# Reordering the preparation block across ScalarE, GpSimd, VectorE and TensorE (query-weight fold, its high/low split, small loads), and shifting the output-weight low split by one slot

A Trainium2 kernel in raw Bass, reviewed for correctness before it was run.

## The reference

~~~python
import numpy as np
import jax
import jax.numpy as jnp
def _softmax(x, axis=-1):
    return jax.nn.softmax(x, axis=axis)
def _gelu(x):
    return jax.nn.gelu(x, approximate=True)
def _silu(x):
    return jax.nn.silu(x)
def _sigmoid(x):
    return jax.nn.sigmoid(x)
def _layernorm(x, axis=-1, eps=1e-05):
    m = jnp.mean(x, axis=axis, keepdims=True)
    v = jnp.var(x, axis=axis, keepdims=True)
    return (x - m) / jnp.sqrt(v + eps)
def _scatter_add(tgt, idx, src, axis=0):
    return tgt.at[idx].add(src)
def _segment_sum(src, seg, n):
    return jax.ops.segment_sum(src, seg, n)
kernel_name = 'mk_xattn_ffn_d1_seqx_r8_d1c038'
def setup_inputs(seed: int=0):
    np.random.seed(seed)
    _w = jnp.asarray
    def _rec_inputs():
        import jax
        import jax.numpy as jnp
        _rk = jax.random.key(seed)
        x = -0.0003929 + 0.9999 * jax.random.normal(jax.random.fold_in(_rk, 1), (8, 256, 256), jnp.float32)
        _lenS = 256 - jax.random.randint(jax.random.fold_in(_rk, 7), (8,), 0, max(1, 256 // 4) + 1, jnp.int32)
        _lenS2 = 1601 - jax.random.randint(jax.random.fold_in(_rk, 8), (8,), 0, max(1, 1601 // 4) + 1, jnp.int32)
        _ctx_2048P = jax.random.normal(jax.random.fold_in(_rk, 11), (8, 16, 256), jnp.float32)
        _ctx_2048c = jax.random.dirichlet(jax.random.fold_in(_rk, 511), 0.3 * jnp.ones((16,), jnp.float32), (8, 1601))
        _ctx_2048t = jnp.einsum('bsk,bkd->bsd', _ctx_2048c, _ctx_2048P)
        _ctx_2048t = _ctx_2048t * jax.lax.rsqrt(jnp.mean(jnp.square(_ctx_2048t)) + 1e-12) * 0.953939
        ctx_2048 = -1.39393e-06 + 0.999914 * (_ctx_2048t + 0.3 * jax.random.normal(jax.random.fold_in(_rk, 611), (8, 1601, 256), jnp.float32))
        itok_BxS_0_1023 = jax.random.randint(jax.random.fold_in(_rk, 12), (8, 256), 0, 128, jnp.int32)
        return (x, ctx_2048, itok_BxS_0_1023)
    x, ctx_2048, itok_BxS_0_1023 = _rec_inputs()
    def _L0_xattn_setup():
        import jax, jax.numpy as jnp
        import numpy as np
        B, Lq, Lk = (2, 512, 128)
        Q_DIM, KV_DIM = (256, 256)
        H, HD = (16, 128)
        KVC, QC, R = (64, 96, 64)
        LOOKBACK = 8
        NEG = -1e+30
        def _rope(x, L):
            half = x.shape[-1] // 2
            inv_freq = 1.0 / 10000.0 ** (jnp.arange(half, dtype=jnp.float32) / half)
            ang = jnp.arange(L, dtype=jnp.float32)[:, None] * inv_freq
            cos, sin = (jnp.cos(ang), jnp.sin(ang))
            x1, x2 = (x[..., :half], x[..., half:])
            return jnp.concatenate([x1 * cos - x2 * sin, x1 * sin + x2 * cos], axis=-1)
        key = jax.random.key(seed)
        ks = jax.random.split(key, 11)
        def w(k, shape, fan_in):
            return jax.random.normal(k, shape, jnp.float32) / np.sqrt(fan_in).astype(np.float32)
        return {'q': jax.random.normal(ks[0], (B, Lq, Q_DIM), jnp.float32), 'kv': jax.random.normal(ks[1], (B, Lk, KV_DIM), jnp.float32), 'seg_id': jnp.sort(jax.random.randint(ks[2], (B, Lq), 0, Lk), axis=-1), 'W_kvc': w(ks[3], (KV_DIM, KVC), KV_DIM), 'W_dq': w(ks[4], (Q_DIM, QC), Q_DIM), 'W_uq': w(ks[5], (QC, H * HD), QC), 'W_qr': w(ks[6], (QC, H * R), QC), 'W_uk': w(ks[7], (KVC, H * HD), KVC), 'W_kr': w(ks[8], (KVC, R), KVC), 'W_uv': w(ks[9], (KVC, H * HD), KVC), 'W_o': w(ks[10], (H * HD, Q_DIM), H * HD)}
    _L0_xattn_all = _L0_xattn_setup()
    _L0_xattn_in = {k: v for k, v in _L0_xattn_all.items() if k in ('W_kvc', 'W_dq', 'W_uq', 'W_qr', 'W_uk', 'W_kr', 'W_uv', 'W_o')}
    del _L0_xattn_all
    def _L0_ffn_setup():
        import jax, jax.numpy as jnp
        import numpy as np
        N, S, D = (8, 256, 256)
        O = 256
        E = 8
        K = 2
        key = jax.random.key(seed)
        ks = jax.random.split(key, 5)
        scale_in = 1.0 / np.sqrt(D)
        x = jax.random.normal(ks[0], (N, S, D), dtype=jnp.float32)
        gate_w = jax.random.uniform(ks[1], (D, E), dtype=jnp.float32, minval=-scale_in, maxval=scale_in)
        gate_b = jax.random.uniform(ks[2], (E,), dtype=jnp.float32, minval=-scale_in, maxval=scale_in)
        expert_w = jax.random.uniform(ks[3], (E, D, O), dtype=jnp.float32, minval=-scale_in, maxval=scale_in)
        expert_b = jax.random.uniform(ks[4], (E, O), dtype=jnp.float32, minval=-scale_in, maxval=scale_in)
        return {'x': x, 'gate_w': gate_w, 'gate_b': gate_b, 'expert_w': expert_w, 'expert_b': expert_b}
    _L0_ffn_all = _L0_ffn_setup()
    _L0_ffn_in = {k: v for k, v in _L0_ffn_all.items() if k in ('gate_w', 'gate_b', 'expert_w', 'expert_b')}
    del _L0_ffn_all
    return {'x': x, 'ctx_2048': ctx_2048, 'itok_BxS_0_1023': itok_BxS_0_1023, 'L0_xattn_W_kvc': _L0_xattn_in['W_kvc'], 'L0_xattn_W_dq': _L0_xattn_in['W_dq'], 'L0_xattn_W_uq': _L0_xattn_in['W_uq'], 'L0_xattn_W_qr': _L0_xattn_in['W_qr'], 'L0_xattn_W_uk': _L0_xattn_in['W_uk'], 'L0_xattn_W_kr': _L0_xattn_in['W_kr'], 'L0_xattn_W_uv': _L0_xattn_in['W_uv'], 'L0_xattn_W_o': _L0_xattn_in['W_o'], 'L0_ffn_gate_w': _L0_ffn_in['gate_w'], 'L0_ffn_gate_b': _L0_ffn_in['gate_b'], 'L0_ffn_expert_w': _L0_ffn_in['expert_w'], 'L0_ffn_expert_b': _L0_ffn_in['expert_b']}
def reference(x, ctx_2048, itok_BxS_0_1023, L0_xattn_W_kvc, L0_xattn_W_dq, L0_xattn_W_uq, L0_xattn_W_qr, L0_xattn_W_uk, L0_xattn_W_kr, L0_xattn_W_uv, L0_xattn_W_o, L0_ffn_gate_w, L0_ffn_gate_b, L0_ffn_expert_w, L0_ffn_expert_b):
    import jax
    import jax.numpy as jnp
    def _L0_xattn_ref(q, kv, seg_id, W_kvc, W_dq, W_uq, W_qr, W_uk, W_kr, W_uv, W_o):
        import jax, jax.numpy as jnp
        import numpy as np
        B, Lq, Lk = (2, 512, 128)
        Q_DIM, KV_DIM = (256, 256)
        H, HD = (16, 128)
        KVC, QC, R = (64, 96, 64)
        LOOKBACK = 8
        NEG = -1e+30
        def _rope(x, L):
            half = x.shape[-1] // 2
            inv_freq = 1.0 / 10000.0 ** (jnp.arange(half, dtype=jnp.float32) / half)
            ang = jnp.arange(L, dtype=jnp.float32)[:, None] * inv_freq
            cos, sin = (jnp.cos(ang), jnp.sin(ang))
            x1, x2 = (x[..., :half], x[..., half:])
            return jnp.concatenate([x1 * cos - x2 * sin, x1 * sin + x2 * cos], axis=-1)
        b, lq, _ = q.shape
        lk = kv.shape[1]
        kv_c = kv @ W_kvc
        q_c = q @ W_dq
        q_nope = (q_c @ W_uq).reshape(b, lq, H, HD).transpose(0, 2, 1, 3)
        q_rope = (q_c @ W_qr).reshape(b, lq, H, R).transpose(0, 2, 1, 3)
        k_nope = (kv_c @ W_uk).reshape(b, lk, H, HD)
        v = (kv_c @ W_uv).reshape(b, lk, H, HD)
        k_rope = kv_c @ W_kr
        q_rope = _rope(q_rope, lq)
        k_rope = _rope(k_rope, lk)
        scale = 1.0 / np.sqrt(HD + R).astype(np.float32)
        scores = (jnp.einsum('bhqd,bkhd->bhqk', q_nope, k_nope) + jnp.einsum('bhqr,bkr->bhqk', q_rope, k_rope)) * scale
        k_ids = jnp.arange(lk)[None, None, :]
        qs = seg_id[:, :, None]
        good = (k_ids <= qs) & (k_ids >= qs - LOOKBACK)
        scores = jnp.where(good[:, None, :, :], scores, NEG)
        attn = jax.nn.softmax(scores, axis=-1)
        out = jnp.einsum('bhqk,bkhd->bqhd', attn, v).reshape(b, lq, H * HD)
        return out @ W_o
    def _L0_ffn_ref(x, gate_w, gate_b, expert_w, expert_b):
        import jax, jax.numpy as jnp
        import numpy as np
        N, S, D = (8, 256, 256)
        O = 256
        E = 8
        K = 2
        gate_logits = jnp.einsum('nsd,de->nse', x, gate_w) + gate_b
        _, top_idx = jax.lax.top_k(gate_logits, K)
        all_out = jax.nn.relu(jnp.einsum('nsd,edo->nseo', x, expert_w) + expert_b)
        sel = jnp.take_along_axis(all_out, top_idx[..., None], axis=2)
        return sel.mean(axis=2)
    x = x + _L0_xattn_ref(_layernorm(x, axis=-1), ctx_2048, itok_BxS_0_1023, L0_xattn_W_kvc, L0_xattn_W_dq, L0_xattn_W_uq, L0_xattn_W_qr, L0_xattn_W_uk, L0_xattn_W_kr, L0_xattn_W_uv, L0_xattn_W_o)
    x = x + _L0_ffn_ref(_layernorm(x, axis=-1), L0_ffn_gate_w, L0_ffn_gate_b, L0_ffn_expert_w, L0_ffn_expert_b)
    return x
_drawn_inputs = setup_inputs
def setup_inputs(seed=0):
    import zlib
    import numpy as np
    out = dict(_drawn_inputs(seed))
    spreads = {}
    factors = {'L0_ffn_expert_b': 3.963}
    for name, (base, spread) in spreads.items():
        noise = np.random.default_rng([zlib.crc32(name.encode()), seed]).standard_normal(out[name].shape)
        drawn = base * np.exp(spread * noise) if base else spread * noise
        out[name] = jnp.asarray(drawn.astype(out[name].dtype))
    for name, factor in factors.items():
        out[name] = (out[name] * factor).astype(out[name].dtype)
    return out
~~~

## The kernel before

This version passed the check below.

Parts that the change does not touch are left out, as marked.

~~~python
from contextlib import ExitStack
import numpy as np
import concourse.bass as bass
from concourse import mybir
F32 = mybir.dt.float32
F32R = mybir.dt.float32r
BF16 = mybir.dt.bfloat16
I32 = mybir.dt.int32
ALU = mybir.AluOpType
ACT = mybir.ActivationFunctionType
AX = mybir.AxisListType
P = 128
B, L, D = 8, 256, 256
LK = 1601
H, HD = 16, 128
KVC, QC, R = 64, 96, 64
LOOKBACK = 8
NE, O = 8, 256
EPS = 1e-5
NEG = -1e30
SCALE = float(np.float32(1.0) / np.sqrt(HD + R).astype(np.float32))
DC = D // P
TPB = L // P
TILES = B * TPB
HG = 4
GPT = H // HG
GROUPS = TILES * GPT
SLOTS = TPB * GPT
PAIRS = H // 2
KCH = -(-LK // P)
BIG = 3e38
def kernel_program(nc, x, ctx_t, itok, w_kvc, w_dq, w_uq_t, w_qr, w_uk_t, w_kr, w_uv_t, w_o,
                   gate_w, gate_b, expert_w, expert_b, rope, w_kvc_t, out):
    with ExitStack() as ctx:
        def sb(name, shape, dt=F32):
            return ctx.enter_context(nc.sbuf_tensor(name, shape, dt))
        def sem(name):
            return ctx.enter_context(nc.semaphore(name))
        psum = ctx.enter_context(nc.psum_tensor("psum", [P, 8 * 512], F32))
# ... lines 40 to 46 left out
        wg_hi, wg_lo = sb("wg_hi", [P, DC, NE], F32R), sb("wg_lo", [P, DC, NE], F32R)
        gate_bias = sb("gate_bias", [P, NE])
        bias3 = sb("bias3", [3, NE * O], BF16)
        ones3 = sb("ones3", [3, P], BF16)
        ident = sb("ident", [P, P])
        kidx = sb("kidx", [P, P])
        ropeq = sb("ropeq", [P, TPB, 2, R])
        wcat = sb("wcat", [P, DC, P])
        wkvc = wcat[:, :, 0:KVC]
        wkr = sb("wkr", [KVC, R])
        kcat = sb("kcat", [P, B, P])
        kT_all = sb("kT_all", [P, B, P])
        seg_i = sb("seg_i", [P, TILES], I32)
# ... lines 60 to 65 left out
        def S(name):
            if name not in block_sems:
                block_sems[name] = sem(name)
            return block_sems[name]
        qc_hi = [sb(f"qc_hi{i}", [QC, P], F32R) for i in range(2)]
        qc_lo = [sb(f"qc_lo{i}", [QC, P], F32R) for i in range(2)]
        seg_t = sb("seg_t", [P, 2])
        x2 = [sb(f"x2_{i}", [P, D]) for i in range(2)]
# ... lines 74 to 83 left out
        def tmp(name, shape, dt=F32):
            return prep_only.enter_context(nc.sbuf_tensor(name, shape, dt))
        ctxT = tmp("ctxT", [P, DC, B, P])
        wkvcT = tmp("wkvcT", [KVC, D])
        wdq = tmp("wdq", [P, DC, QC])
        wuqT = tmp("wuqT", [P, H, QC])
        wukT = tmp("wukT", [P, H, KVC])
        wqr = tmp("wqr", [QC, H, R])
        ropek = tmp("ropek", [P, 2, R])
        ka, kb = tmp("ka", [P, B // 2, R]), tmp("kb", [P, B // 2, R])
# ... lines 94 to 98 left out
        rstd_all = tmp("rstd_all", [P, TILES])
        eb = tmp("eb", [16, P])
        eb_r = tmp("eb_r", [16, 2, P])
        eb3 = tmp("eb3", [16, 3, P], BF16)
# ... lines 103 to 132 left out
        def _(act):
            act.dma_start(wkvcT[:], w_kvc_t).then_inc(S("ld_kv"), 16)
            act.dma_start(wkr[:], w_kr).then_inc(S("ld_kv"), 16)
            act.dma_start(wkvc, w_kvc.rearrange("(c p) n -> p c n", p=P)).then_inc(S("ld_kv"), 16)
            act.dma_start(wdq[:], w_dq.rearrange("(c p) n -> p c n", p=P)).then_inc(S("ld_wdq"), 16)
            act.dma_start(wuqT[:], w_uq_t.rearrange("(h p) n -> p h n", p=P)).then_inc(S("ld_wuq"), 16)
            act.dma_start(wqr[:], w_qr.rearrange("c (h r) -> c h r", r=R)).then_inc(S("ld_wqr"), 16)
            act.wait_ge(S("ones_set"), 3)
            act.copy(table_probe[:], ones_col[:]).then_inc(S("table_loaded"), 1)
            def copy_xT(i):
                act.wait_ge(S("xT_mm"), i + 1)
                if i > 1:
                    act.wait_ge(S("qc_mm"), i - 1)
                for c in range(DC):
                    act.copy(xnT[i % 2][:, c, :], bank[6 + c]).then_inc(S("xT_sb"), 1)
            def copy_qc(i):
                act.wait_ge(S("qc_mm"), i + 1)
                act.copy(qc_all[:, 512 * i:512 * i + 512], bank[2 + i % 2][0:QC, :]).then_inc(S("qc_sb"), 1)
            copy_xT(0)
            copy_xT(1)
            copy_qc(0)
            copy_xT(2)
            copy_qc(1)
            act.wait_ge(S("kT_mm"), 1)
            for i in range(2):
                act.copy(kT_all[:, 4 * i:4 * i + 4, :],
                         bank[i].rearrange("p (b k) -> p b k", b=4)).then_inc(S("kT_sb"), 1)
            act.wait_ge(S("fold_q_mm"), 1)
            for i in range(2):
                act.copy(wq_hi[:, 8 * i:8 * i + 8, 0:KVC],
                         bank[4 + i][0:QC, :].rearrange("p (h n) -> p h n", h=8)).then_inc(S("wq_hi_done"), 1)
            copy_xT(3)
            act.wait_ge(S("ld_wqr"), 16)
            act.copy(wq_hi[:, :, KVC:P], wqr[:]).then_inc(S("wq_hi_done"), 1)
            copy_qc(2)
            copy_qc(3)
        @prep.gpsimd
        def _(pool):
            pool.memset(half_neg[:], -0.5).then_inc(S("half_set"), 1)
            pool.memset(ident[:], 0.0).then_inc(S("ident_zero"), 1)
            pool.iota(kidx_i[:], [[1, P]], base=0, channel_multiplier=0).then_inc(S("iota_done"), 1)
            pool.wait_ge(S("ident_zero"), 1)
            pool.affine_select(out=ident[:], in_=ident[:], compare_op=ALU.not_equal, fill=1.0, base=0,
                               pattern=[[-1, P]], channel_multiplier=1).then_inc(S("ident_done"), 1)
            pool.memset(ones_col[:], 1.0).then_inc(S("ones_set"), 1)
            pool.memset(ones3[:], 1.0).then_inc(S("ones_set"), 1)
            pool.memset(ones8[:], 1.0).then_inc(S("ones_set"), 1)
            pool.memset(v_hi[:].bitcast(F32), 0.0).then_inc(S("v_zero"), 1)
            pool.memset(v_lo[:].bitcast(F32), 0.0).then_inc(S("v_zero"), 1)
            pool.dma_start(ropek[:], rope[0:P, :].rearrange("p (a n) -> p a n", a=2)).then_inc(S("ld_rope"), 16)
            pool.dma_start(seg_i[:], itok).then_inc(S("ld_seg"), 16)
            pool.dma_start(eb[:], expert_b.rearrange("e (a n) -> (e a) n", n=P)).then_inc(S("ld_eb_wg"), 16)
            pool.dma_start(wg[:], gate_w.rearrange("(c p) n -> p c n", p=P)).then_inc(S("ld_eb_wg"), 16)
            pool.dma_start(gate_bias[:], gate_b.partition_broadcast(P)).then_inc(S("ld_gate_bias"), 16)
            pool.wait_ge(S("half_set"), 1)
            for i in range(4):
                pool.wait_ge(S("veps_done"), i + 1)
                t = slice(4 * i, 4 * i + 4)
                pool.tensor_tensor(rstd_all[:, t], veps_all[:, t], half_neg[:, t], ALU.pow).then_inc(S("rstd_done"), 1)
            pool.wait_ge(S("wq_hi_done"), 3)
            pool.tensor_tensor(wq_lo[:, :, KVC:P], wqr[:], wq_hi[:, :, KVC:P].bitcast(F32), ALU.subtract).then_inc(S("wq_lo_done"), 1)
        @prep.vector
        def _(dve):
            def norm_stats(i):
                dve.wait_ge(S(f"ld_x{i}"), 16)
                for t in range(4 * i, 4 * i + 4):
                    dve.bn_stats(st_all[:, t, :], x_all[:, t, :]).then_inc(S("st_done"), 1)
                dve.wait_ge(S("st_done"), 4 * i + 4)
                for t in range(4 * i, 4 * i + 4):
                    dve.bn_aggr(mv_all[:, t, :], st_all[:, t, :]).then_inc(S("mv_done"), 1)
                dve.wait_ge(S("mv_done"), 4 * i + 4)
                dve.tensor_scalar(veps_all[:, 4 * i:4 * i + 4], mv_all[:, 4 * i:4 * i + 4, 1], EPS, None,
                                  ALU.add).then_inc(S("veps_done"), 1)
            def norm_apply(i):
                dve.wait_ge(S("rstd_done"), i + 1)
                if i > 1:
                    dve.wait_ge(S("xT_mm"), i - 1)
                for t in range(4 * i, 4 * i + 4):
                    dve.tensor_scalar(xn[i % 2][:, t % 4, :], x_all[:, t, :], mv_all[:, t, 0:1], rstd_all[:, t:t + 1],
                                      ALU.subtract, ALU.mult).then_inc(S("xn_done"), 1)
            norm_stats(0)
            norm_apply(0)
            norm_stats(1)
            dve.wait_ge(S("wkk_mm"), 1)
            dve.tensor_copy(wcat[:, :, KVC:P], bank[4][:, 0:DC * R].rearrange("p (c n) -> p c n", c=DC)).then_inc(S("wkk_sb"), 1)
            dve.wait_ge(S("ld_seg"), 16)
            dve.tensor_copy(seg[:, :, 0], seg_i[:]).then_inc(S("seg_f"), 1)
            dve.wait_ge(S("seg_f"), 1)
            dve.tensor_scalar(seg[:, :, 1], seg[:, :, 0], float(-LOOKBACK), None, ALU.add).then_inc(S("seg_f"), 1)
            dve.tensor_scalar(in_lo[:], seg[:, :, 0], 0.0, None, ALU.is_ge).then_inc(S("seg_f"), 1)
            dve.wait_ge(S("seg_f"), 3)
            dve.scalar_tensor_tensor(out=in_both[:], in0=seg[:, :, 0], scalar=float(P - 1), in1=in_lo[:],
                                     op0=ALU.is_le, op1=ALU.mult).then_inc(S("seg_f"), 1)
            dve.wait_ge(S("seg_f"), 4)
            dve.tensor_reduce(row_ok[:], in_both[:], AX.X, ALU.min).then_inc(S("row_ok_done"), 1)
            dve.wait_ge(S("iota_done"), 1)
            dve.tensor_copy(kidx[:], kidx_i[:]).then_inc(S("kidx_done"), 1)
            norm_apply(1)
            norm_stats(2)
            dve.wait_ge(S("ld_rope"), 16)
            for i in range(2):
                dve.wait_ge(S("k_mm"), i + 1)
                bs = slice(4 * i, 4 * i + 4)
                rows = bank[i].rearrange("p (b n) -> p b n", b=4)
                dve.tensor_copy(kcat[:, bs, 0:KVC], rows[:, :, 0:KVC]).then_inc(S("kcat_done"), 1)
                kr = rows[:, :, KVC:P]
                cos = ropek[:, 0:1, :].to_broadcast([P, 4, R])
                sin = ropek[:, 1:2, :].to_broadcast([P, 4, R]).rearrange("p b (a n) -> p b a n", a=2)
                if i > 0:
                    dve.wait_ge(S("kcat_done"), 2)
                dve.tensor_tensor(ka[:], kr, cos, ALU.mult).then_inc(S("kparts"), 1)
                dve.tensor_tensor(kb[:].rearrange("p b (a n) -> p b a n", a=2),
                                  kr.rearrange("p b (a n) -> p b a n", a=2)[:, :, ::-1, :], sin, ALU.mult
                                  ).then_inc(S("kparts"), 1)
                dve.wait_ge(S("kparts"), 2 * i + 2)
                dve.tensor_tensor(kcat[:, bs, KVC:P], ka[:], kb[:], ALU.add).then_inc(S("kcat_done"), 1)
            norm_apply(2)
            dve.wait_ge(S("ok_mm"), 1)
            dve.tensor_scalar(flag[:], bank[5][0:1, 0:1], float(P), None, ALU.is_ge).then_inc(S("flag_done"), 1)
            norm_stats(3)
            dve.wait_ge(S("ld_eb_wg"), 32)
            dve.tensor_copy(wg_hi[:], wg[:]).then_inc(S("wg_done"), 1)
            dve.tensor_copy(eb3[:, 0, :], eb[:]).then_inc(S("eb_step"), 1)
            dve.wait_ge(S("wg_done"), 1)
            dve.tensor_tensor(wg_lo[:], wg[:], wg_hi[:].bitcast(F32), ALU.subtract).then_inc(S("wg_done"), 1)
            for r in range(2):
                dve.wait_ge(S("eb_step"), 2 * r + 1)
                src = eb[:] if r == 0 else eb_r[:, 0, :]
                dve.tensor_tensor(eb_r[:, r, :], src, eb3[:, r, :], ALU.subtract).then_inc(S("eb_step"), 1)
                dve.wait_ge(S("eb_step"), 2 * r + 2)
                dve.tensor_copy(eb3[:, r + 1, :], eb_r[:, r, :]).then_inc(S("eb_step"), 1)
            norm_apply(3)
            for i in range(2):
                dve.wait_ge(S("wq_hi_done"), i + 1)
                dve.tensor_tensor(wq_lo[:, 8 * i:8 * i + 8, 0:KVC],
                                  bank[4 + i][0:QC, :].rearrange("p (h n) -> p h n", h=8),
                                  wq_hi[:, 8 * i:8 * i + 8, 0:KVC].bitcast(F32), ALU.subtract).then_inc(S("wq_lo_done"), 1)
        @prep.tensor
        def _(pe):
            pe.wait_ge(S("ident_done"), 1)
            pe.wait_ge(S("ld_wdq"), 16)
            def xT(i):
                pe.wait_ge(S("xn_done"), 4 * i + 4)
                if i > 0:
                    pe.wait_ge(S("xT_sb"), DC * i)
                for t in range(4):
                    for c in range(DC):
                        mm = pe.transpose(bank[6 + c][:, P * t:P * t + P], xn[i % 2][:, t, P * c:P * c + P], ident[:])
                mm.then_inc(S("xT_mm"), 1)
            def q_latent(i):
                pe.wait_ge(S("xT_sb"), DC * (i + 1))
                if i > 1:
                    pe.wait_ge(S("qc_sb"), i - 1)
                for c in range(DC):
                    mm = pe.matmul(bank[2 + i % 2][0:QC, :], wdq[:, c, :], xnT[i % 2][:, c, :], start=(c == 0), stop=(c == DC - 1))
                mm.then_inc(S("qc_mm"), 1)
            xT(0)
            pe.wait_ge(S("ld_kv"), 48)
            for c in range(DC):
                mm = pe.matmul(bank[4][:, R * c:R * c + R], wkvcT[:, P * c:P * c + P], wkr[:], start=True, stop=True)
            mm.then_inc(S("wkk_mm"), 1)
            pe.wait_ge(S("ld_ctx"), 16 * DC)
            pe.wait_ge(S("wkk_sb"), 1)
            for b in range(B):
                for c in range(DC):
                    mm = pe.matmul(bank[b // 4][:, P * (b % 4):P * (b % 4) + P], ctxT[:, c, b, :], wcat[:, c, :],
                                   start=(c == 0), stop=(c == DC - 1))
                if b % 4 == 3:
                    mm.then_inc(S("k_mm"), 1)
            xT(1)
            q_latent(0)
            pe.wait_ge(S("row_ok_done"), 1)
            pe.wait_ge(S("ones_set"), 3)
            pe.matmul(bank[5][0:1, 0:1], row_ok[:], ones_col[:], start=True, stop=True).then_inc(S("ok_mm"), 1)
            xT(2)
            q_latent(1)
            pe.wait_ge(S("kcat_done"), 4)
            for b in range(B):
                mm = pe.transpose(bank[b // 4][:, P * (b % 4):P * (b % 4) + P], kcat[:, b, :], ident[:])
            mm.then_inc(S("kT_mm"), 1)
            pe.wait_ge(S("ld_wuq"), 32)
            pe.wait_ge(S("wkk_sb"), 1)
            pe.wait_ge(S("flag_done"), 1)
            for h in range(H):
                mm = pe.matmul(bank[4 + h // 8][0:QC, KVC * (h % 8):KVC * (h % 8) + KVC], wuqT[:, h, :], wukT[:, h, :],
                               start=True, stop=True)
            mm.then_inc(S("fold_q_mm"), 1)
            xT(3)
            q_latent(2)
            q_latent(3)
        prep_only.close()
        general_mem = ExitStack()
        def gb(name, shape, dt=F32):
            return general_mem.enter_context(nc.sbuf_tensor(name, shape, dt))
        LP = KCH * P
        ctx_l = gb("ctx_l", [P, DC, LP])
        kcat_l, kT_l = gb("kcat_l", [P, KCH, P]), gb("kT_l", [P, LP])
        rope_l = gb("rope_l", [P, KCH, 2, R])
        kidx_l, mask_l, le_l = gb("kidx_l", [P, LP]), gb("mask_l", [P, LP]), gb("le_l", [P, LP])
        sc_l = gb("sc_l", [P, LP])
        kvT_l = sc_l[0:KVC, :]
        pT_l = le_l[:, :].rearrange("p (k n) -> p k n", k=KCH)
        q_l, q_h, qT_h = gb("q_l", [P, H, P]), gb("q_h", [P, P]), gb("qT_h", [P, P])
        ra_l, rb_l = gb("ra_l", [P, 8, R]), gb("rb_l", [P, 8, R])
        mx_l, sum_l, rec_l = gb("mx_l", [P, 1]), gb("sum_l", [P, 1]), gb("rec_l", [P, 1])
        o_l = gb("o_l", [P, H * KVC])
        oT_hi_l, oT_lo_l = gb("oT_hi_l", [P, PAIRS, P], F32R), gb("oT_lo_l", [P, PAIRS, P], F32R)
        general_mem.close()
        q_sb = [sb(f"q_sb{i}", [P, HG, P]) for i in range(2)]
# ... lines 342 to 357 left out
        B_Q, B_E, B_QT, B_PT, _, _, B_Y, B_X = bank
        B_S = psum[:, 4 * 512:6 * 512].rearrange("p (h a n) -> p h a n", h=HG, a=2)
        B_O = B_X
# ... lines 361 to 373 left out
        def at_least(eng, name, n):
            if not isinstance(n, int) or n > 0:
                eng.wait_ge(m[name], n)
        def live(i, end):
            return not isinstance(i, int) or 0 <= i < end
        fold_bank = [B_E, B_Y]
        def fold_o(pe, n):
# ... lines 381 to 390 left out
        def wo_high(act, n):
            act.wait_ge(m["fold_o_mm"], n + 1)
            act.copy(wo_hi[:, 2 * n:2 * n + 2, :], fold_bank[n % 2].rearrange("p (q n) -> p q n", q=2)).then_inc(m["wo_hi_done"], 1)
        def wo_low(dve, n):
            dve.wait_ge(m["wo_hi_done"], n + 1)
            dve.tensor_tensor(wo_lo[:, 2 * n:2 * n + 2, :], fold_bank[n % 2].rearrange("p (q n) -> p q n", q=2),
                              wo_hi[:, 2 * n:2 * n + 2, :].bitcast(F32), ALU.subtract).then_inc(m["wo_lo_done"], 1)
        def expert_piece(n):
            return n % DC, slice(512 * (n // DC), 512 * (n // DC) + 512)
        def we_high(act, n):
            c, cols = expert_piece(n)
            if n == 0:
                act.wait_ge(S("ld_we"), 16)
            act.copy(we_hi[:, c, cols], we_raw[:, c, cols]).then_inc(m["we_hi_done"], 1)
        def we_low(pool, n):
            c, cols = expert_piece(n)
            pool.wait_ge(m["we_hi_done"], n + 1)
            pool.tensor_tensor(we_lo[:, c, cols], we_raw[:, c, cols], we_hi[:, c, cols].bitcast(F32), ALU.subtract
                               ).then_inc(m["we_lo_done"], 1)
        FOLD_SLOTS = (-3, -1)
        FOLDS, EXPERT_PIECES = PAIRS // 2, DC * NE // 2
        def piece_of(i, count):
            return isinstance(i, int) and 0 <= i < count
        main = ctx.enter_context(nc.Block())
        def walk(eng, slot):
# ... lines 416 to 426 left out
        PIECES = [(512 * n, min(512, LP - 512 * n)) for n in range(4)]
        SEEN = [(at, min(n, LK - at)) for at, n in PIECES]
        CHUNKS = [(c, min(P, LK - P * c)) for c in range(KCH)]
# ... lines 430 to 456 left out
        def general_pe(pe):
# ... lines 458 to 481 left out
            def tile(b, j, t):
# ... lines 483 to 490 left out
                with pe.Fori(0, H) as h:
                    n = H * t + h + 1
                    pe.wait_ge(m["g_qh"], n)
                    pe.transpose(bank[4][:, 0:P], q_h[:], ident[:]).then_inc(m["g_qhT_mm"], 1)
                    pe.wait_ge(m["g_qhT_sb"], n)
                    for i, (at, w) in enumerate(SEEN):
# ... lines 497 to 533 left out
        def general_act(act):
# ... lines 535 to 538 left out
            def batch(b):
                act.wait_ge(m["g_kvT_mm"], b + 1)
                for n, (at, w) in enumerate(PIECES):
                    act.copy(kvT_l[:, at:at + w], bank[n][0:KVC, 0:w]).then_inc(m["g_kvT_sb"], 1)
                act.wait_ge(m["g_kT_mm"], b + 1)
                for n, (at, w) in enumerate(PIECES):
                    act.copy(kT_l[:, at:at + w], bank[n][:, 0:w]).then_inc(m["g_kT_sb"], 1)
            def tile(b, j, t):
                with act.Fori(0, H) as h:
                    n = H * t + h + 1
                    act.wait_ge(m["g_qhT_mm"], n)
                    act.copy(qT_h[:], bank[4][:, 0:P]).then_inc(m["g_qhT_sb"], 1)
                    act.wait_ge(m["g_shifted"], n)
                    act.activation(sc_l[:, 0:LK], sc_l[:, 0:LK], ACT.Exp, accum_out=sum_l[:]).then_inc(m["g_exp"], 1)
                    act.wait_ge(m["g_pT_mm"], n)
                    for k, w in CHUNKS:
                        act.copy(pT_l[0:w, k, :], bank[4 + k // 4][0:w, P * (k % 4):P * (k % 4) + P]).then_inc(m["g_pT_sb"], 1)
                act.wait_ge(m["g_oT_mm"], t + 1)
                for n in range(2):
                    act.copy(oT_hi_l[:, 4 * n:4 * n + 4, :], bank[4 + n][:, :].rearrange("p (q n) -> p q n", q=4)
                             ).then_inc(m["g_oT_hi"], 1)
                act.wait_ge(m["g_xT_mm"], t + 1)
                act.copy(xT_hi[0][:], B_X[:, 0:D].rearrange("p (c n) -> p c n", c=DC)).then_inc(m["g_xT_hi"], 1)
                act.wait_ge(m["g_gates"], t + 1)
                act.wait_ge(m["g_e_mm"], t + 1)
# ... lines 564 to 578 left out
        def general_dve(dve, carry_wait, top_two):
# ... lines 580 to 607 left out
            def tile(b, j, t):
# ... lines 609 to 618 left out
                dve.wait_ge(m["g_qc"], 2 * t + 1)
                dve.tensor_tensor(qc_lo[0][:], q, qc_hi[0][:].bitcast(F32), ALU.subtract).then_inc(m["g_qc"], 1)
                dve.wait_ge(m["g_q_mm"], t + 1)
                cos = ropeq[:, j, 0:1, :].to_broadcast([P, HG, R])
# ... lines 623 to 648 left out
                for n in range(2):
                    dve.wait_ge(m["g_oT_hi"], 2 * (t + 1))
                    dve.tensor_tensor(oT_lo_l[:, 4 * n:4 * n + 4, :], bank[4 + n][:, :].rearrange("p (q n) -> p q n", q=4),
                                      oT_hi_l[:, 4 * n:4 * n + 4, :].bitcast(F32), ALU.subtract).then_inc(m["g_oT_lo"], 1)
                dve.wait_ge(m["g_y_mm"], t + 1)
                dve.tensor_tensor(x2[0][:], B_Y[:, 0:D], x_all[:, bass.ds(t, 1), :].rearrange("p a d -> p (a d)"),
# ... lines 655 to 662 left out
                dve.wait_ge(m["g_rstd"], t + 1)
                dve.tensor_scalar(x2n[:], x2[0][:], mv2[:, 0:1], rstd2[:], ALU.subtract, ALU.mult).then_inc(m["g_x2n"], 1)
                dve.wait_ge(m["g_xT_hi"], t + 1)
                dve.tensor_tensor(xT_lo[0][:], B_X[:, 0:D].rearrange("p (c n) -> p c n", c=DC), xT_hi[0][:].bitcast(F32),
                                  ALU.subtract).then_inc(m["g_xT_lo"], 1)
                dve.wait_ge(m["g_gate_mm"], t + 1)
                top_two("g_topk", 6 * t)
# ... lines 670 to 680 left out
        def _(pe):
            def slot(b, k):
                i, g, t = SLOTS * b + k, k % GPT, TPB * b + k // GPT
                r = k % 2
                if live(i + 1, GROUPS):
# ... lines 686 to 691 left out
                    mm3(pe, B_Q[:, :], qc_hi[j1][:], qc_lo[j1][:], wq_hi[:, hs, :].rearrange("p h n -> p (h n)"),
                        wq_lo[:, hs, :].rearrange("p h n -> p (h n)")).then_inc(m["q_done"], 1)
                if live(i, GROUPS):
                    if k % SLOTS == 0:
# ... lines 696 to 788 left out
        def _(act):
            def slot(b, k):
# ... lines 791 to 800 left out
                if live(i - 1, GROUPS):
                    at_least(act, "pT_done", i)
                    at_least(act, "pv_done", i - 2)
                    act.copy(pT_hi[1 - r][:], B_PT[:, :].rearrange("p (h n) -> p h n", h=HG)).then_inc(m["pT_hi_done"], 1)
                if live(i + 1, GROUPS):
                    at_least(act, "qT_done", i + 2)
                    at_least(act, "s_done", i)
                    act.copy(qT_hi[1 - r][:], B_QT[:, :].rearrange("p (h n) -> p h n", h=HG)).then_inc(m["qT_hi_done"], 1)
                if g == 3 and live(t - 1, TILES):
                    j = (k // GPT - 1) % 2
                    at_least(act, "xT_done", t)
                    at_least(act, "e_done", GPT * (t - 2))
                    act.copy(xT_hi[j][:], B_X[:, 0:D].rearrange("p (c n) -> p c n", c=DC)).then_inc(m["xT_hi_done"], 1)
                if live(i, GROUPS):
                    at_least(act, "score_max", i + 1)
# ... lines 816 to 823 left out
                if live(i - 1, GROUPS):
                    at_least(act, "pv_done", i)
                    at_least(act, "y_done", i - 2)
                    act.copy(oT_hi[1 - r][:], B_O[:, 0:D].rearrange("p (q n) -> p q n", q=2)).then_inc(m["oT_hi_done"], 1)
                f = i - 8
                if live(f, GROUPS):
# ... lines 830 to 845 left out
        def _(pool):
            def slot(b, k):
# ... lines 848 to 857 left out
                if live(f, GROUPS):
# ... lines 859 to 867 left out
                    pool.tensor_tensor(acc[j][:], acc[j][:], eout[1 - r][:, 1, :], ALU.add).then_inc(m["acc_step"], 1)
                if g == 2 and live(t - 1, TILES):
                    at_least(pool, "ln_step", 3 * t)
                    at_least(pool, "x2n_done", t - 1)
                    pool.tensor_tensor(rstd2[:], veps2[:], half_neg[:, 0:1], ALU.pow).then_inc(m["rstd2_done"], 1)
                tq = TPB * b + k // GPT + 1
                if g == 1 and live(tq, TILES):
                    pool.tensor_copy(seg_t[:], seg[:, bass.ds(tq, 1), :].rearrange("p a n -> p (a n)")).then_inc(m["mask_step"], 1)
                    at_least(pool, "mask_step", 4 * tq + 1)
                    pool.sem_inc(m["waits_passed"], 1)
                    pool.tensor_scalar(m_after[:], kidx[:], seg_t[:, 0:1], NEG, ALU.is_gt, ALU.mult).then_inc(m["mask_step"], 1)
                if g == 2 and live(tq, TILES):
                    at_least(pool, "mask_step", 4 * tq + 1)
                    pool.sem_inc(m["waits_passed"], 1)
                    pool.tensor_scalar(m_before[:], kidx[:], seg_t[:, 1:2], NEG, ALU.is_lt, ALU.mult).then_inc(m["mask_step"], 1)
                if g == 3 and live(tq, TILES):
                    at_least(pool, "mask_step", 4 * tq + 3)
                    at_least(pool, "s2_masked", i + 1)
# ... lines 886 to 897 left out
        def _(dve):
            dve.wait_ge(S("ld_ropeq"), 16)
            dve.wait_ge(S("ld_gate_bias"), 16)
            def carry_wait():
                dve.sem_inc(m["waits_passed"], 1)
            def top_two(step_sem, n, steps=range(7)):
                for step in steps:
                    if step > 0:
                        dve.wait_ge(m[step_sem], n + step)
                    if step == 0:
                        dve.tensor_tensor(logit[:], B_X[:, D:D + NE], gate_bias[:], ALU.add).then_inc(m[step_sem], 1)
                    elif step == 1:
                        carry_wait()
# ... lines 911 to 922 left out
            def slot(b, k):
# ... lines 924 to 926 left out
                if live(i - 2, GROUPS):
                    at_least(dve, "oT_hi_done", i - 1)
                    at_least(dve, "y_done", i - 3)
                    dve.tensor_tensor(oT_lo[r][:], B_O[:, 0:D].rearrange("p (q n) -> p q n", q=2),
                                      oT_hi[r][:].bitcast(F32), ALU.subtract).then_inc(m["oT_lo_done"], 1)
                if live(i + 1, GROUPS):
                    j1 = ((k + 1) // GPT) % 2
# ... lines 934 to 939 left out
                    dve.tensor_tensor(rope_b[1 - r][:].rearrange("p h (a n) -> p h a n", a=2),
                                      a.rearrange("p h (a n) -> p h a n", a=2)[:, :, ::-1, :], sin,
                                      ALU.mult).then_inc(m["rope_parts"], 1)
                if (k - 1) % SLOTS == 0 and live(bv, B):
                    at_least(dve, "pv_done", SLOTS * bv)
                    kv = kcat[:, bass.ds(bv, 1), 0:KVC]
                    dve.tensor_copy(v_hi[:, 1:2, :], kv).then_inc(m["v_hi_done"], 1)
                    dve.wait_ge(m["v_hi_done"], bv + 1)
                    dve.tensor_tensor(v_lo[:, 1:2, :], kv, v_hi[:, 1:2, :].bitcast(F32), ALU.subtract).then_inc(m["v_split"], 1)
                if live(i, GROUPS):
                    at_least(dve, "s_done", i + 1)
                    if g == 0:
                        at_least(dve, "mask_step", 4 * (t + 1))
                    dve.tensor_tensor(s2m[:], B_S[:, :, 1, :], mask[:, :].unsqueeze(1).to_broadcast([P, HG, P]),
                                      ALU.add).then_inc(m["s2_masked"], 1)
                if live(i, GROUPS):
                    at_least(dve, "s2_masked", i + 1)
                    at_least(dve, "exp_done", i - 1)
                    carry_wait()
                    for h in range(HG):
                        e = dve.tensor_tensor_reduce(nsc[r][:, h, :], B_S[:, h, 0, :], s2m[:, h, :], -SCALE, BIG,
                                                     ALU.add, ALU.min, nmax[r][:, h:h + 1])
                    e.then_inc(m["score_max"], 1)
                if isinstance(i, int) and i - 1 in FOLD_SLOTS:
                    wo_low(dve, i + 2)
                    wo_low(dve, i + 3)
                if g == 1 and live(t - 1, TILES):
                    j = (k // GPT - 1) % 2
                    at_least(dve, "y_done", GPT * t)
                    at_least(dve, "acc_step", 2 * GPT * (t - 3) + 1)
                    dve.tensor_tensor(x2[j][:], B_Y[:, 0:D], x_all[:, bass.ds(t - 1, 1), :].rearrange("p a d -> p (a d)"),
                                      ALU.add).then_inc(m["x2_done"], 1)
                if g == 0 and live(t - 2, TILES):
                    at_least(dve, "gate_done", t - 1)
                    top_two("gate_step", 6 * (t - 2), [0])
                if live(i - 1, GROUPS):
                    at_least(dve, "pT_hi_done", i)
                    at_least(dve, "pv_done", i - 2)
                    dve.tensor_tensor(pT_lo[1 - r][:], B_PT[:, :].rearrange("p (h n) -> p h n", h=HG),
                                      pT_hi[1 - r][:].bitcast(F32), ALU.subtract).then_inc(m["pT_lo_done"], 1)
                if g == 0 and live(t - 2, TILES):
                    top_two("gate_step", 6 * (t - 2), [1])
                if g == 1 and live(t - 1, TILES):
                    dve.wait_ge(m["x2_done"], t)
                    dve.bn_stats(st2[:], x2[j][:]).then_inc(m["ln_step"], 1)
                if g == 3 and live(t - 1, TILES):
                    j = (k // GPT - 1) % 2
                    at_least(dve, "xT_hi_done", t)
                    at_least(dve, "e_done", GPT * (t - 2))
                    dve.tensor_tensor(xT_lo[j][:], B_X[:, 0:D].rearrange("p (c n) -> p c n", c=DC), xT_hi[j][:].bitcast(F32),
                                      ALU.subtract).then_inc(m["xT_lo_done"], 1)
                if live(i + 1, GROUPS):
                    at_least(dve, "qT_hi_done", i + 2)
                    at_least(dve, "s_done", i)
                    dve.tensor_tensor(qT_lo[1 - r][:], B_QT[:, :].rearrange("p (h n) -> p h n", h=HG), qT_hi[1 - r][:].bitcast(F32),
                                      ALU.subtract).then_inc(m["qT_lo_done"], 1)
                if g == 0 and live(t - 2, TILES):
                    top_two("gate_step", 6 * (t - 2), [2])
                if g == 1 and live(t - 1, TILES):
                    dve.wait_ge(m["ln_step"], 3 * t - 2)
                    at_least(dve, "x2n_done", t - 1)
                    carry_wait()
                    dve.bn_aggr(mv2[:], st2[:]).then_inc(m["ln_step"], 1)
                if g == 0 and live(t - 2, TILES):
                    top_two("gate_step", 6 * (t - 2), [3, 4])
                bk = b + (k + 1) // SLOTS
                if (k + 1) % SLOTS == 0 and live(bk, B):
                    at_least(dve, "s_done", SLOTS * bk)
                    kk = kT_all[:, bass.ds(bk, 1), :].rearrange("p a n -> p (a n)")
                    dve.tensor_copy(kT_hl[:, 0, :], kk).then_inc(m["k_hi_done"], 1)
                    dve.wait_ge(m["k_hi_done"], bk + 1)
                    dve.tensor_tensor(kT_hl[:, 1, :], kk, kT_hl[:, 0, :].bitcast(F32), ALU.subtract).then_inc(m["k_split"], 1)
                tq = TPB * b + k // GPT + 1
                if g == 2 and live(tq, TILES):
                    jq = (k // GPT + 1) % 2
                    at_least(dve, "q_done", GPT * (tq - 1))
                    q = qc_all[:, bass.ds(P * tq, P)]
                    dve.tensor_copy(qc_hi[jq][:], q).then_inc(m["qc_hi_done"], 1)
                    dve.wait_ge(m["qc_hi_done"], tq + 1)
                    dve.tensor_tensor(qc_lo[jq][:], q, qc_hi[jq][:].bitcast(F32), ALU.subtract).then_inc(m["qc_split"], 1)
                if g == 1 and live(t - 1, TILES):
                    dve.wait_ge(m["ln_step"], 3 * t - 1)
                    dve.tensor_scalar(veps2[:], mv2[:, 1:2], EPS, None, ALU.add).then_inc(m["ln_step"], 1)
                if live(i, GROUPS):
                    at_least(dve, "exp_done", i + 1)
                    at_least(dve, "prob_normed", i - 1)
                    dve.reciprocal(prec[r][:], psum_h[r][:]).then_inc(m["recip_done"], 1)
                if g == 0 and live(t - 2, TILES):
                    j = (k // GPT - 2) % 2
                    top_two("gate_step", 6 * (t - 2), [5, 6])
                    at_least(dve, "relu_done", GPT * (t - 3))
                    dve.tensor_scalar(gates[j][:], gt2[:], 0.5, None, ALU.mult).then_inc(m["gates_ready"], 1)
                if g == 2 and live(t - 1, TILES):
                    j = (k // GPT - 1) % 2
                    at_least(dve, "rstd2_done", t)
                    at_least(dve, "xT_done", t - 1)
                    dve.tensor_scalar(x2n[:], x2[j][:], mv2[:, 0:1], rstd2[:], ALU.subtract, ALU.mult).then_inc(m["x2n_done"], 1)
            near = dve.value_load(flag[0:1, 0:1], min_val=0, max_val=1)
            with dve.If(near == 1):
# ... lines 1039 to 1054 left out
_INS = ["x", "ctx_t", "itok", "w_kvc", "w_dq", "w_uq_t", "w_qr", "w_uk_t", "w_kr", "w_uv_t", "w_o",
        "gate_w", "gate_b", "expert_w", "expert_b", "rope", "w_kvc_t"]
def rope_table():
    half = R // 2
# ... lines 1059 to 1062 left out
def kernel(x, ctx_2048, itok_BxS_0_1023, L0_xattn_W_kvc, L0_xattn_W_dq, L0_xattn_W_uq, L0_xattn_W_qr, L0_xattn_W_uk,
# ... lines 1064 to 1077 left out
    args = [nc.dram_tensor(f"in_{n}", a.shape, mybir.dt.from_np(a.dtype), kind="ExternalInput").ap()
            for n, a in arrays.items()]
    out = nc.dram_tensor("out", (TILES, P, D), F32, kind="ExternalOutput").ap()
# ... lines 1081 to 1084 left out
~~~

## The change

The change moves the 16 query-weight fold matmuls ahead of `q_latent(1)` and the key transposes. ScalarE's `wq_hi` copies and VectorE's `wq_lo` subtractions move earlier to follow them, so the split is ready well before the main loop. The expert-bias and gate-bias loads are issued after the first `rstd_all` power, so the first normalisation is not held behind their issue. In the main loop the `wo_low` subtractions run one slot later, which gives the high copies more time.

~~~diff
--- before.py
+++ after.py
@@ -151,20 +151,20 @@
             copy_xT(0)
             copy_xT(1)
             copy_qc(0)
             copy_xT(2)
+            act.wait_ge(S("fold_q_mm"), 1)
+            for i in range(2):
+                act.copy(wq_hi[:, 8 * i:8 * i + 8, 0:KVC],
+                         bank[4 + i][0:QC, :].rearrange("p (h n) -> p h n", h=8)).then_inc(S("wq_hi_done"), 1)
             copy_qc(1)
             act.wait_ge(S("kT_mm"), 1)
             for i in range(2):
                 act.copy(kT_all[:, 4 * i:4 * i + 4, :],
                          bank[i].rearrange("p (b k) -> p b k", b=4)).then_inc(S("kT_sb"), 1)
-            act.wait_ge(S("fold_q_mm"), 1)
-            for i in range(2):
-                act.copy(wq_hi[:, 8 * i:8 * i + 8, 0:KVC],
-                         bank[4 + i][0:QC, :].rearrange("p (h n) -> p h n", h=8)).then_inc(S("wq_hi_done"), 1)
-            copy_xT(3)
             act.wait_ge(S("ld_wqr"), 16)
             act.copy(wq_hi[:, :, KVC:P], wqr[:]).then_inc(S("wq_hi_done"), 1)
+            copy_xT(3)
             copy_qc(2)
             copy_qc(3)
         @prep.gpsimd
         def _(pool):
@@ -180,16 +180,17 @@
             pool.memset(v_hi[:].bitcast(F32), 0.0).then_inc(S("v_zero"), 1)
             pool.memset(v_lo[:].bitcast(F32), 0.0).then_inc(S("v_zero"), 1)
             pool.dma_start(ropek[:], rope[0:P, :].rearrange("p (a n) -> p a n", a=2)).then_inc(S("ld_rope"), 16)
             pool.dma_start(seg_i[:], itok).then_inc(S("ld_seg"), 16)
-            pool.dma_start(eb[:], expert_b.rearrange("e (a n) -> (e a) n", n=P)).then_inc(S("ld_eb_wg"), 16)
             pool.dma_start(wg[:], gate_w.rearrange("(c p) n -> p c n", p=P)).then_inc(S("ld_eb_wg"), 16)
-            pool.dma_start(gate_bias[:], gate_b.partition_broadcast(P)).then_inc(S("ld_gate_bias"), 16)
             pool.wait_ge(S("half_set"), 1)
             for i in range(4):
                 pool.wait_ge(S("veps_done"), i + 1)
                 t = slice(4 * i, 4 * i + 4)
                 pool.tensor_tensor(rstd_all[:, t], veps_all[:, t], half_neg[:, t], ALU.pow).then_inc(S("rstd_done"), 1)
+                if i == 0:
+                    pool.dma_start(eb[:], expert_b.rearrange("e (a n) -> (e a) n", n=P)).then_inc(S("ld_eb_wg"), 16)
+                    pool.dma_start(gate_bias[:], gate_b.partition_broadcast(P)).then_inc(S("ld_gate_bias"), 16)
             pool.wait_ge(S("wq_hi_done"), 3)
             pool.tensor_tensor(wq_lo[:, :, KVC:P], wqr[:], wq_hi[:, :, KVC:P].bitcast(F32), ALU.subtract).then_inc(S("wq_lo_done"), 1)
         @prep.vector
         def _(dve):
@@ -227,9 +228,8 @@
             dve.tensor_reduce(row_ok[:], in_both[:], AX.X, ALU.min).then_inc(S("row_ok_done"), 1)
             dve.wait_ge(S("iota_done"), 1)
             dve.tensor_copy(kidx[:], kidx_i[:]).then_inc(S("kidx_done"), 1)
             norm_apply(1)
-            norm_stats(2)
             dve.wait_ge(S("ld_rope"), 16)
             for i in range(2):
                 dve.wait_ge(S("k_mm"), i + 1)
                 bs = slice(4 * i, 4 * i + 4)
@@ -245,9 +245,15 @@
                                   kr.rearrange("p b (a n) -> p b a n", a=2)[:, :, ::-1, :], sin, ALU.mult
                                   ).then_inc(S("kparts"), 1)
                 dve.wait_ge(S("kparts"), 2 * i + 2)
                 dve.tensor_tensor(kcat[:, bs, KVC:P], ka[:], kb[:], ALU.add).then_inc(S("kcat_done"), 1)
+            norm_stats(2)
             norm_apply(2)
+            for i in range(2):
+                dve.wait_ge(S("wq_hi_done"), i + 1)
+                dve.tensor_tensor(wq_lo[:, 8 * i:8 * i + 8, 0:KVC],
+                                  bank[4 + i][0:QC, :].rearrange("p (h n) -> p h n", h=8),
+                                  wq_hi[:, 8 * i:8 * i + 8, 0:KVC].bitcast(F32), ALU.subtract).then_inc(S("wq_lo_done"), 1)
             dve.wait_ge(S("ok_mm"), 1)
             dve.tensor_scalar(flag[:], bank[5][0:1, 0:1], float(P), None, ALU.is_ge).then_inc(S("flag_done"), 1)
             norm_stats(3)
             dve.wait_ge(S("ld_eb_wg"), 32)
@@ -261,13 +267,8 @@
                 dve.tensor_tensor(eb_r[:, r, :], src, eb3[:, r, :], ALU.subtract).then_inc(S("eb_step"), 1)
                 dve.wait_ge(S("eb_step"), 2 * r + 2)
                 dve.tensor_copy(eb3[:, r + 1, :], eb_r[:, r, :]).then_inc(S("eb_step"), 1)
             norm_apply(3)
-            for i in range(2):
-                dve.wait_ge(S("wq_hi_done"), i + 1)
-                dve.tensor_tensor(wq_lo[:, 8 * i:8 * i + 8, 0:KVC],
-                                  bank[4 + i][0:QC, :].rearrange("p (h n) -> p h n", h=8),
-                                  wq_hi[:, 8 * i:8 * i + 8, 0:KVC].bitcast(F32), ALU.subtract).then_inc(S("wq_lo_done"), 1)
         @prep.tensor
         def _(pe):
             pe.wait_ge(S("ident_done"), 1)
             pe.wait_ge(S("ld_wdq"), 16)
@@ -304,20 +305,20 @@
             pe.wait_ge(S("row_ok_done"), 1)
             pe.wait_ge(S("ones_set"), 3)
             pe.matmul(bank[5][0:1, 0:1], row_ok[:], ones_col[:], start=True, stop=True).then_inc(S("ok_mm"), 1)
             xT(2)
-            q_latent(1)
-            pe.wait_ge(S("kcat_done"), 4)
-            for b in range(B):
-                mm = pe.transpose(bank[b // 4][:, P * (b % 4):P * (b % 4) + P], kcat[:, b, :], ident[:])
-            mm.then_inc(S("kT_mm"), 1)
             pe.wait_ge(S("ld_wuq"), 32)
             pe.wait_ge(S("wkk_sb"), 1)
             pe.wait_ge(S("flag_done"), 1)
             for h in range(H):
                 mm = pe.matmul(bank[4 + h // 8][0:QC, KVC * (h % 8):KVC * (h % 8) + KVC], wuqT[:, h, :], wukT[:, h, :],
                                start=True, stop=True)
             mm.then_inc(S("fold_q_mm"), 1)
+            q_latent(1)
+            pe.wait_ge(S("kcat_done"), 4)
+            for b in range(B):
+                mm = pe.transpose(bank[b // 4][:, P * (b % 4):P * (b % 4) + P], kcat[:, b, :], ident[:])
+            mm.then_inc(S("kT_mm"), 1)
             xT(3)
             q_latent(2)
             q_latent(3)
         prep_only.close()
@@ -959,11 +960,11 @@
                     for h in range(HG):
                         e = dve.tensor_tensor_reduce(nsc[r][:, h, :], B_S[:, h, 0, :], s2m[:, h, :], -SCALE, BIG,
                                                      ALU.add, ALU.min, nmax[r][:, h:h + 1])
                     e.then_inc(m["score_max"], 1)
-                if isinstance(i, int) and i - 1 in FOLD_SLOTS:
+                if isinstance(i, int) and i - 2 in FOLD_SLOTS:
+                    wo_low(dve, i + 1)
                     wo_low(dve, i + 2)
-                    wo_low(dve, i + 3)
                 if g == 1 and live(t - 1, TILES):
                     j = (k // GPT - 1) % 2
                     at_least(dve, "y_done", GPT * t)
                     at_least(dve, "acc_step", 2 * GPT * (t - 3) + 1)
~~~

## The check

The check is the build for the chip, then a run in the instruction-level simulator with its race detector on. The run must end, and the outputs must be finite and agree with the reference within bounds. The ways it can end:

A. it passes
B. a data race: two accesses to the same memory (SBUF, PSUM or DRAM) that nothing orders, a PSUM bank conflict among them
C. a semaphore race: a wait that different increments can meet, or an increment or clear that is not ordered with a wait and can change what the wait sees
D. deadlock or hang: instructions wait on each other for ever, whether the build finds the cycle, the simulator stops, or the run times out
E. NaN or inf turns up in an output or on the way
F. wrong values: finite, but they differ from the reference by more than the check allows
G. a read of memory that was never written or still holds another tile's data, or an access out of bounds
H. the build refuses the kernel: no space, an operand or instruction that the hardware rules do not allow, or a check of the builder such as low-precision accumulation
I. the chip stops the program with an error

## The review, before the run

**Least trusted place: the fold of the query weights in `prep`.** Three engines were reordered around it, so their new orders need tracing together.

- TensorE, after `xT(2)`, runs `pe.wait_ge(S("ld_wuq"), 32)`, `pe.wait_ge(S("wkk_sb"), 1)` and `pe.wait_ge(S("flag_done"), 1)`. Then come the fold matmuls into `bank[4]` and `bank[5]`, and `fold_q_mm` += 1.
- The `flag_done` wait is needed. `ok_mm` wrote `bank[5][0:1, 0:1]`, and VectorE must read it before heads 8 to 15 overwrite that bank.
- ScalarE, after `copy_xT(2)`, runs `act.wait_ge(S("fold_q_mm"), 1)`. Only then do the two copies raise `wq_hi_done` to 1 and 2. The third increment, from the `wqr` copy, comes later in the same stream.
- VectorE, after `norm_apply(2)`, now runs `dve.wait_ge(S("wq_hi_done"), i + 1)` for i = 0 and 1. Only after both does it reach `dve.wait_ge(S("ok_mm"), 1)` and the `flag` comparison that increments `flag_done`.

With numbers:
- VectorE stops at `wq_hi_done >= 1` with the value 0.
- ScalarE stops at `fold_q_mm >= 1` with the value 0.
- TensorE stops at `flag_done >= 1` with the value 0.
- The instruction that would raise `flag_done` stands behind VectorE's stopped wait.

This is a closed cycle: `flag_done` → `fold_q_mm` → `wq_hi_done` → `flag_done`. Each semaphore has one producing engine in the code shown, each engine issues in order, and none of the waits depends on input data.

The old order was free of it. The `flag` comparison came right after `norm_apply(2)`, and the `wq_lo` subtractions came last, after `norm_apply(3)`.

**Do all three engines reach that point?** Yes.
- `norm_apply(2)` needs `rstd_done >= 3` and `xT_mm >= 1`. GpSimd supplies the first from `veps_done`, and the moved DMAs after i = 0 wait on nothing.
- `xT(2)` needs `xn_done >= 12` and `xT_sb >= 4`, both reached.
- `copy_xT(2)` needs `xT_mm >= 3` and `qc_mm >= 1`, and `q_latent(0)` precedes `xT(2)`.
- From TensorE the key loop needs only `k_mm` 1 and 2, issued before `xT(1)`.

GpSimd finishes its powers through i = 2, then waits for `veps_done >= 4`. That increment belongs to `norm_stats(3)`, which also stands behind VectorE's stop. The main block is never entered.

**Checked and found sound**
- `bank[4]`: the fold overwrites the `wkk` product only after `wkk_sb >= 1`.
- `bank[0]` and `bank[1]`: the key transposes still wait for `kcat_done >= 4`, which follows VectorE's reads.
- `bank[2]` and `bank[3]`: `q_latent(2)` waits for `qc_sb >= 1`, and `q_latent(3)` for 2.
- `bank[6]` and `bank[7]`: `xT(3)` waits for `xT_sb >= 6`. ScalarE's `copy_xT(3)` waits for `qc_mm >= 2` before reusing `xnT[1]`.
- `ld_eb_wg`: two loads give 32, and VectorE waits for the full 32, so swapping their order is harmless.
- `gate_bias` is guarded in the main loop by `ld_gate_bias >= 16`.
- Shapes, dtypes and numerics are unchanged; the arithmetic is only moved.

**Second doubt.** `i - 2 in FOLD_SLOTS` now puts `wo_low` at i = -1 (n = 0, 1) and i = 1 (n = 2, 3). It also requires `isinstance(i, int)`. If slot 1 had a symbolic index, the last two would never be emitted. If the first output projection did not wait for `wo_lo_done`, it could read early. The `walk` body and `fold_o` are not shown, so this stays open, but the prep stall comes before it.

Nothing ahead of the stall loses an ordering, so no race should be reported first.

Chances: A 1%, B 1%, C 1%, D 95%, E 0.5%, F 0.5%, G 0.5%, H 0.5%, I 0%.

Forecast: D

## The result

The version deadlocked.

~~~text
DeadlockException: Deadlock detected!
simulate(): machine quiescent with 60 timeline(s) still parked — deadlock:
  core 0 I-101: parked on DeviceAcquire { device: Engine { engine: Activation, component: WAIT_STAGE }, role: OTHER, parts: DeviceParts { mask: 65535, mode: 0 } }
  core 0 I-135: parked on SemWait { wait: SyncWait { sync_type: semaphore, id: 134, ant_name: Some("veps_done"), wait_mode: sem_ge_imm, wait_value: Some(4), wait_reg: None }, receive_overhead_ns: 35 }
  core 0 I-137: parked on DeviceAcquire { device: Engine { engine: Pool, component: WAIT_STAGE }, role: OTHER, parts: DeviceParts { mask: 65535, mode: 0 } }
  core 0 I-220: parked on SemWait { wait: SyncWait { sync_type: semaphore, id: 123, ant_name: Some("wq_hi_done"), wait_mode: sem_ge_imm, wait_value: Some(1), wait_reg: None }, receive_overhead_ns: 7 }
  core 0 I-222: parked on DeviceAcquire { device: Engine { engine: DVE, component: WAIT_STAGE }, role: OTHER, parts: DeviceParts { mask: 65535, mode: 0 } }
  core 0 I-224: parked on DeviceAcquire { device: Engine { engine: DVE, component: WAIT_STAGE }, role: OTHER, parts: DeviceParts { mask: 65535, mode: 0 } }
  core 0 I-226: parked on DeviceAcquire { device: Engine { engine: DVE, component: WAIT_STAGE }, role: OTHER, parts: DeviceParts { mask: 65535, mode: 0 } }
  core 0 I-227: parked on DeviceAcquire { device: Engine { engine: DVE, component: WAIT_STAGE }, role: OTHER, parts: DeviceParts { mask: 65535, mode: 0 } }
  core 0 I-228: parked on DeviceAcquire { device: Engine { engine: DVE, component: WAIT_STAGE }, role: OTHER, parts: DeviceParts { mask: 65535, mode: 0 } }
  core 0 I-229: parked on DeviceAcquire { device: Engine { engine: DVE, component: WAIT_STAGE }, role: OTHER, parts: DeviceParts { mask: 65535, mode: 0 } }
  core 0 I-231: parked on DeviceAcquire { device: Engine { engine: DVE, component: WAIT_STAGE }, role: OTHER, parts: DeviceParts { mask: 65535, mode: 0 } }
  core 0 I-232: parked on DeviceAcquire { device: Engine { engine: DVE, component: WAIT_STAGE }, role: OTHER, parts: DeviceParts { mask: 65535, mode: 0 } }
  core 0 I-238: parked on DeviceAcquire { device: Engine { engine: DVE, component: ISSUE_QUEUE }, role: OTHER, parts: DeviceParts { mask: 65535, mode: 0 } }
  core 0 I-319: parked on DeviceAcquire { device: Engine { engine: PE, component: WAIT_STAGE }, role: OTHER, parts: DeviceParts { mask: 65535, mode: 0 } }
  core 0 I-319: parked on SemWait { wait: SyncWait { sync_type: semaphore, id: 150, ant_name: Some("flag_done"), wait_mode: sem_ge_imm, w
~~~

## The repair

A later version passed the same check. Against the failing version:

~~~diff
--- before.py
+++ after.py
@@ -242,26 +242,26 @@
                     dve.wait_ge(S("kcat_done"), 2)
                 dve.tensor_tensor(ka[:], kr, cos, ALU.mult).then_inc(S("kparts"), 1)
                 dve.tensor_tensor(kb[:].rearrange("p b (a n) -> p b a n", a=2),
                                   kr.rearrange("p b (a n) -> p b a n", a=2)[:, :, ::-1, :], sin, ALU.mult
                                   ).then_inc(S("kparts"), 1)
                 dve.wait_ge(S("kparts"), 2 * i + 2)
                 dve.tensor_tensor(kcat[:, bs, KVC:P], ka[:], kb[:], ALU.add).then_inc(S("kcat_done"), 1)
             norm_stats(2)
             norm_apply(2)
+            dve.wait_ge(S("ok_mm"), 1)
+            dve.tensor_scalar(flag[:], bank[5][0:1, 0:1], float(P), None, ALU.is_ge).then_inc(S("flag_done"), 1)
+            norm_stats(3)
             for i in range(2):
                 dve.wait_ge(S("wq_hi_done"), i + 1)
                 dve.tensor_tensor(wq_lo[:, 8 * i:8 * i + 8, 0:KVC],
                                   bank[4 + i][0:QC, :].rearrange("p (h n) -> p h n", h=8),
                                   wq_hi[:, 8 * i:8 * i + 8, 0:KVC].bitcast(F32), ALU.subtract).then_inc(S("wq_lo_done"), 1)
-            dve.wait_ge(S("ok_mm"), 1)
-            dve.tensor_scalar(flag[:], bank[5][0:1, 0:1], float(P), None, ALU.is_ge).then_inc(S("flag_done"), 1)
-            norm_stats(3)
             dve.wait_ge(S("ld_eb_wg"), 32)
             dve.tensor_copy(wg_hi[:], wg[:]).then_inc(S("wg_done"), 1)
             dve.tensor_copy(eb3[:, 0, :], eb[:]).then_inc(S("eb_step"), 1)
             dve.wait_ge(S("wg_done"), 1)
             dve.tensor_tensor(wg_lo[:], wg[:], wg_hi[:].bitcast(F32), ALU.subtract).then_inc(S("wg_done"), 1)
             for r in range(2):
                 dve.wait_ge(S("eb_step"), 2 * r + 1)
                 src = eb[:] if r == 0 else eb_r[:, 0, :]
                 dve.tensor_tensor(eb_r[:, r, :], src, eb3[:, r, :], ALU.subtract).then_inc(S("eb_step"), 1)
~~~

## Which parts matter

Each of these was run through the same check:

- only the part of the repair at lines 251 to 251 (from `for i in range(2):`) of the failing version: failed with a data race ("RaceCondition: Single-core race (core 0) / READ(st_all) without proper synchronization with prior op WRITE(st_all) which is DVE instruction #68, but this READ is only synchronized with DVE instructions through #63. / Prior Instruction I-240 : DVE BNStats wait:S[ld_x3]>=16 out=[dt.float32@st_all_set+72:[[96, 128], [1, 6]]] in=[dt.float32@x_all_set+3072:[[4096, 128], [1, 256]]]  update:S[st_done]++1")
- only the part of the repair at lines 256 to 258 (from `dve.wait_ge(S("ok_mm"), 1)`) of the failing version: deadlocked, as before

## Why

The fault is the new place of two VectorE subtractions relative to the `flag` comparison. It closes a cycle of three engines in `prep`. The links through the fold on TensorE and the copies on ScalarE stood in the version before too, so by the code the move on VectorE alone would close the cycle: not run.

Order inside each stream of the failing version:

- **VectorE**, after `norm_apply(2)`: first `dve.wait_ge(S("wq_hi_done"), i + 1)` with the `wq_lo` subtractions, then `dve.wait_ge(S("ok_mm"), 1)` and the comparison that increments `flag_done`.
- **TensorE**, after `xT(2)`: first `pe.wait_ge(S("flag_done"), 1)`, then the fold matmuls that increment `fold_q_mm`.
- **ScalarE**, after `copy_xT(2)`: first `act.wait_ge(S("fold_q_mm"), 1)`, then the copies that increment `wq_hi_done`.

VectorE therefore waits for ScalarE, ScalarE for TensorE, and TensorE for a VectorE instruction placed behind VectorE's own wait. All three semaphores stay at 0. The version before kept the comparison ahead of the subtractions, so it had no cycle.

The message fits. I-220 is parked on `wq_hi_done` at 1; in the code shown only VectorE waits for that value, since GpSimd waits for 3. I-319, on PE, is parked on `flag_done`. I-135 is parked on `veps_done` at 4: GpSimd is a victim, because `norm_stats(3)` stands behind VectorE's stop. The printed part of the message shows no wait on `fold_q_mm`, so ScalarE's link rests on the code.

The repair puts the `ok_mm` wait, the comparison and `norm_stats(3)` ahead of the subtraction loop, and deletes them from their later place. `flag_done` now rises without needing `wq_hi_done`, so the fold, the copies and the subtractions follow in turn. This is a cure. The `flag_done` wait stays, and it still keeps heads 8 to 15 from overwriting `bank[5]` before VectorE has read the count there.

The runs of parts:

- **Insertion alone** ended in a race on `st_all`, because `norm_stats(3)` then exists twice. Count VectorE's compute instructions from 1. `norm_apply(2)` ends at #54, the inserted comparison is #55, and the first `norm_stats(3)` is #56 to #64. The subtractions are #65 and #66, the second comparison is #67, and the second `norm_stats(3)` starts at #68.
  - The message names write #68 at offset 72, which is tile 12 at 6 values per tile.
  - The first copy already took `st_done` to 16, so the second copy's wait for `4 * i + 4` = 16 passes at once and orders nothing against #68.
  - The racing read lies behind #65 and #66 in the stream, so VectorE had passed the waits where the failing version stopped.
  - The insertion is thus what breaks the cycle, and this race belongs only to the half-applied repair.
- **Deletion alone** deadlocked. That version has no increment of `flag_done` at all, nor the fourth of `veps_done`. Its purpose is to remove the duplicate.

Moving `norm_stats(3)` is not needed to break the cycle. Moving only the `ok_mm` wait and the comparison above the loop should be enough: not run.

The GpSimd load order, the ScalarE order, the later `norm_stats(2)` and the one-slot shift of `wo_low` are unchanged in the version that passed, so none of them alone is the fault. The runs do not show whether the reordering gained any time.

## On a chip

It should hang a chip too, though no chip run is shown. The wait cycle is in the code, the Trainium skill's PSUM page says the ScalarE and VectorE queues are strict FIFO and matmuls start in program order, and its page on debugging hangs names unsatisfiable semaphore waits as a cause of hangs.

## The review in hindsight

The forecast was right, and so was the cause. The deciding step was to write each engine's new order side by side and put a value on each stopped wait, ending in "`flag_done` → `fold_q_mm` → `wq_hi_done` → `flag_done`". It also checked that all three engines really reach that point. It predicted that GpSimd would stop at `veps_done >= 4`, and I-135 shows exactly that.

Noting that the `flag_done` wait protects `bank[5]` was useful. It shows why the repair moves the comparison rather than dropping the wait.

The second doubt, about `wo_low` and `i - 2 in FOLD_SLOTS`, was rightly left open because `walk` and `fold_o` are not printed. The repaired version passed with that shift unchanged, so it did no harm under this check.

## What to carry to other kernels

When work is moved earlier on one or more in-order engines, list for each moved wait what stands behind it in the same stream, and check that none of it feeds the wait through the other engines. Include the small guards that protect a reused PSUM bank, such as `flag_done` here; they are links in the chain too. When a block is moved, delete the old copy: a second copy that waits for an absolute semaphore count already reached gets no ordering from that wait against its own writes, as the `st_all` race showed.
